# A change to a kernel

A Trainium2 kernel in raw Bass. Each change is traced through the code before it is run; then its result is given, and at the end why.

## The inputs

From the reference program:

~~~python
kernel_name = 'mk_hybrid_d1_jaxref_r4_156df9'
~~~

The reference program's inputs, by name, type and shape:

~~~text
L0_attn_a_x: float32 [2, 2048, 256]
L0_attn_a_Wq: float32 [16, 256, 16]
L0_attn_a_Wk: float32 [16, 256, 16]
L0_attn_a_Wv: float32 [16, 256, 16]
L0_attn_b_in_proj_w: float32 [8, 1024, 256]
L0_attn_b_conv_w: float32 [8, 512, 1, 4]
L0_attn_b_conv_b: float32 [8, 512]
L0_attn_b_out_proj_w: float32 [8, 256, 512]
L0_attn_b_router_w1: float32 [128, 256]
L0_attn_b_router_w2: float32 [8, 128]
L0_ffn_weight: float32 [256, 256]
~~~

## The kernel

This version passes the check below. Parts that the changes do not touch are left out, as marked.

~~~python
from contextlib import ExitStack
import numpy as np
import concourse.bass as bass
from concourse import mybir
F32 = mybir.dt.float32
F32R = mybir.dt.float32r
BF16 = mybir.dt.bfloat16
ALU = mybir.AluOpType
ACT = mybir.ActivationFunctionType
AX = mybir.AxisListType
P = 128
BATCH, SEQ, EMB = 2, 2048, 256
TOK = BATCH * SEQ
TILES = TOK // P
SBLK = TOK // 512
KC = EMB // P
HEADS, DH = 16, 16
GRP = 4
NGRP = HEADS // GRP
QBLK = SEQ // 512
KTILES = SEQ // P
EXPERTS, INNER, TAPS, RH = 8, 512, 4, 128
CCH = INNER // P
EPS = 1e-5
SCORE_SCALE = float(DH) ** -0.5
NEG = -1e30
SPLIT_Q = (0, 0, 0, 1, 1, 2)
SPLIT_K = (0, 1, 2, 0, 1, 0)
QK_ROWS = DH * len(SPLIT_Q)
MAX_ROWS = 3 * GRP
S_ROWS = QK_ROWS + MAX_ROWS
class Chain:
    def __init__(self, eng, sem, base=0):
        self.eng, self.sem, self.base, self.n = eng, sem, base, 0
    def __call__(self, ins):
        ins.then_inc(self.sem, 1)
        self.n += 1
        self.eng.wait_ge(self.sem, self.base + self.n)
def pipeline(eng, step):
    with eng.Fori(0, SBLK // 2 - 2) as h:
        for j in range(2):
            step(h * 2 + j, j, 3)
    for i in range(SBLK - 4, SBLK):
        step(i, i % 2, SBLK - 1 - i)
class NormBuffers:
    def __init__(self, env, keep):
        sem = env["sem"]
        self.stats = keep("stats", [P, 2, 4, 6])
        self.mean, self.var, self.diff, self.shift = (keep(n, [P, 2, 4]) for n in ("mean", "var", "diff", "shift"))
        self.rstd, self.root, self.sq, self.hv = (keep(n, [P, 2, 4]) for n in ("rstd", "root", "sq", "hv"))
        self.values = {"eps": EPS, "half": 0.5, "quarter": 0.25, "per_emb": 1.0 / EMB, "minus_half": -0.5,
                       "three_halves": 1.5, "zero": 0.0}
        self.const = {n: keep("n_" + n, [P, 4]) for n in self.values}
        self.xn = keep("xn", [P, 2, 4, EMB])
        self.counted = sem("norm_counted")
        self.root_chain, self.root_done = sem("norm_root_chain"), sem("norm_root_done")
        self.normed, self.transposed, self.set = sem("norm_normed"), sem("norm_transposed"), sem("norm_set")
    def constants(self, pool):
        pool.sem_inc(self.root_done, 2)
        pool.sem_inc(self.normed, 2)
        for name, value in self.values.items():
            pool.memset(self.const[name][:], value).then_inc(self.set, 1)
        pool.wait_ge(self.set, len(self.values))
class Norm:
    def __init__(self, env, name, number, on_act=False):
        sem = env["sem"]
        self.env, self.res, self.b, self.base, self.on_act = env, env["res"], env["norm"], number * SBLK, on_act
        self.high_done_s, self.low_done_s = sem(name + "_n_high"), sem(name + "_n_low")
    def place(self, sb, ps, used=None, per=1, outputs=None):
        self.used, self.per, self.outputs = used, per, outputs
        if outputs is None:
            self.xt_hi = sb("xt_hi", [P, 2, KC, 512], F32R)
            self.xt_lo = sb("xt_lo", [P, 2, KC, 512], F32R)
        self.ps_t = ps("ps_t", [P, KC, 512])
    def hi(self, i, j):
        return self.xt_hi[:, j] if self.outputs is None else self.outputs[0][:, :, bass.ds(i * 512, 512)]
    def lo(self, i, j):
        return self.xt_lo[:, j] if self.outputs is None else self.outputs[1][:, :, bass.ds(i * 512, 512)]
    def moments(self, dve, i, j):
        dve.wait_ge(self.b.root_done, i + self.base + 1)
        for t in range(4):
            ins = dve.bn_stats(self.b.stats[:, j, t], self.res[:, i * 4 + t, :])
        ins.then_inc(self.b.counted, 1)
    def root_of(self, pool, i, j):
        s = self.b
        link = Chain(pool, s.root_chain, (i + self.base) * 9)
        c, st = s.const, s.stats[:, j]
        mean, var, diff, y, sq, hv = (b[:, j] for b in (s.mean, s.var, s.diff, s.root, s.sq, s.hv))
        rstd, shift = s.rstd[:, j], s.shift[:, j]
        pool.wait_ge(s.counted, i + self.base + 1)
        pool.wait_ge(s.normed, i + self.base + 1)
        pool.tensor_tensor(mean, st[:, :, 1], st[:, :, 4], ALU.add)
        pool.tensor_tensor(diff, st[:, :, 1], st[:, :, 4], ALU.subtract)
        link(pool.tensor_tensor(var, st[:, :, 2], st[:, :, 5], ALU.add))
        pool.tensor_tensor(mean, mean, c["half"][:], ALU.mult)
        pool.tensor_tensor(diff, diff, diff, ALU.mult)
        link(pool.tensor_tensor(var, var, c["per_emb"][:], ALU.mult))
        pool.tensor_tensor(diff, diff, c["quarter"][:], ALU.mult)
        link(pool.tensor_tensor(var, var, c["eps"][:], ALU.add))
        link(pool.tensor_tensor(var, var, diff, ALU.add))
        pool.tensor_tensor(hv, var, c["minus_half"][:], ALU.mult)
        link(pool.tensor_tensor(y, var, c["minus_half"][:], ALU.pow))
        link(pool.tensor_tensor(sq, y, y, ALU.mult))
        link(pool.tensor_tensor(sq, sq, hv, ALU.mult))
        link(pool.tensor_tensor(sq, sq, c["three_halves"][:], ALU.add))
        pool.tensor_tensor(shift, c["zero"][:], mean, ALU.subtract)
        link(pool.tensor_tensor(rstd, y, sq, ALU.mult))
        pool.tensor_tensor(shift, shift, rstd, ALU.mult).then_inc(s.root_done, 1)
    def apply(self, eng, i, j, on_act=False):
        s = self.b
        eng.wait_ge(s.root_done, i + self.base + 1 + 2)
        eng.wait_ge(s.transposed, i + self.base + 1)
        for t in range(4):
            out, x, rstd = s.xn[:, j, t], self.res[:, i * 4 + t, :], s.rstd[:, j, t:t + 1]
            if on_act:
                ins = eng.activation(out, x, ACT.Identity, bias=s.shift[:, j, t:t + 1], scale=rstd)
            else:
                ins = eng.tensor_scalar(out, x, s.mean[:, j, t:t + 1], rstd, ALU.subtract, ALU.mult)
        ins.then_inc(s.normed, 1)
    def begin(self, dve, ready):
        for i in range(2):
            ready(i)
            self.moments(dve, i, i)
        if not self.on_act:
            self.apply(dve, 0, 0)
        ready(2)
        self.moments(dve, 2, 0)
        if not self.on_act:
            self.apply(dve, 1, 1)
        self.low(dve, 0, 0)
    def begin_act(self, act):
        if self.on_act:
            self.apply(act, 0, 0, True)
            self.apply(act, 1, 1, True)
        self.high(act, 0, 0)
    def turn(self, pe, i, j):
        pe.wait_ge(self.b.normed, i + self.base + 1 + 2)
        pe.wait_ge(self.low_done_s, i + 1)
        for c in range(KC):
            for t in range(4):
                ins = pe.transpose(self.ps_t[:, c, t * P:(t + 1) * P], self.b.xn[:, j, t, c * P:(c + 1) * P],
                                   self.env["ident"][:])
        ins.then_inc(self.b.transposed, 1)
    def high(self, act, i, j):
        act.wait_ge(self.b.transposed, i + self.base + 1 + 2)
        if self.used is not None:
            act.wait_ge(self.used, (i + 1) * self.per)
        act.activation(self.hi(i, j), self.ps_t[:], ACT.Copy).then_inc(self.high_done_s, 1)
    def low(self, dve, i, j):
        dve.wait_ge(self.high_done_s, i + 1)
        dve.tensor_tensor(self.lo(i, j), self.ps_t[:], self.hi(i, j).bitcast(F32), ALU.subtract)\
           .then_inc(self.low_done_s, 1)
    def wait_parts(self, pe, i):
        pe.wait_ge(self.low_done_s, i + 1 + 1)
def load_rows(eng, env, qk_parts, b, g, t):
    buf, split = ((env["q"][b], SPLIT_Q), (env["k"][b], SPLIT_K))[t]
    for r, p in enumerate(split):
        src = qk_parts[t, p, bass.ts(g, GRP * DH), b * SEQ:(b + 1) * SEQ]
        eng.dma_start(buf[DH * r:DH * (r + 1)], src.rearrange("(j d) t -> d j t", d=DH))\
           .then_inc(env["qk_loaded"][b], 16)
def load_qk(sp, env, qk_parts, b, g):
    for t in range(2):
        load_rows(sp, env, qk_parts, b, g, t)
def phase_project(nc, env, consts, x, wq_t, wk_t, wv_t, wf_t, qk_parts):
    with ExitStack() as ctx:
        def sb(name, shape, dt=F32):
            return ctx.enter_context(nc.sbuf_tensor("pj_" + name, shape, dt))
        def ps(name, shape):
            return ctx.enter_context(nc.psum_tensor("pj_" + name, shape, F32))
        def sem(name):
            return env["sem"]("pj_" + name)
        res, v_all = env["res"], env["v_all"]
        part = sb("part", [P, 2, 4, 3, 512], BF16)
        w_raw = sb("w_raw", [P, 3, KC, EMB])
        w_hi = sb("w_hi", [P, 3, KC, EMB], F32R)
        w_lo = sb("w_lo", [P, 3, KC, EMB], F32R)
        rest = sb("rest", [P, 4, 512])
        ps_p = ps("ps_p", [P, 6, 512])
        f_raw, below = sb("f_raw", [P, KC, EMB]), sb("below", [P, KC, EMB])
        absum, abcopy, half, nhalf = (sb(n, [P, 1]) for n in ("absum", "abcopy", "half", "neg_half"))
        w_tern, scale = env["w_tern"], env["scale"]
        loaded_x = [sem(f"loaded_x{n}") for n in ("0", "1", "2", "_rest")]
        loaded_w, loaded_c = sem("loaded_w"), env["const_loaded"]
        w_hi_done, w_lo_done = sem("w_hi"), sem("w_lo")
        projected, first_done, rest_done, mid_done, low_done = (
            sem("projected"), sem("first"), sem("rest"), sem("mid"), sem("low"))
        norm = Norm(env, "pj", 0)
        norm.place(sb, ps, projected, 6)
        v_done, stored = sem("v_done"), env["stored"]
        f_loaded, f_summed, f_total, f_chain = sem("f_loaded"), sem("f_summed"), sem("f_total"), sem("f_chain")
        with nc.Block() as block:
            @block.sync
            def _(sp):
                for j in range(2):
                    sp.sem_inc(stored[j], 64)
                xv = x.rearrange("b (n p) d -> p (b n) d", p=P)
                def load_x(s):
                    sp.dma_start(res[:, 4 * s:4 * s + 4, :], xv[:, 4 * s:4 * s + 4, :]).then_inc(loaded_x[min(s, 3)], 16)
                load_x(0)
                for s, w in enumerate((wq_t, wk_t, wv_t)):
                    sp.dma_start(w_raw[:, s], w.rearrange("(c p) n -> p c n", p=P)).then_inc(loaded_w, 16)
                load_x(1)
                for name, (src, _, _) in consts.items():
                    sp.dma_start(env[name][:], src).then_inc(env["const_loaded"], 16)
                for s in range(2, SBLK):
                    load_x(s)
                sp.dma_start(f_raw[:], wf_t.rearrange("(c p) n -> p c n", p=P)).then_inc(f_loaded, 16)
                def step(i, p, left):
                    for j in range(4):
                        dst = qk_parts[j // 2, :, (j % 2) * P:(j % 2 + 1) * P, bass.ds(i * 512, 512)]
                        sp.wait_ge(low_done, i * 4 + j + 1 + 4)
                        sp.dma_start(dst.rearrange("a p t -> p a t"), part[:, p, j]).then_inc(stored[p], 16)
                    if left == SBLK // 2 - 3:
                        for j in range(2):
                            sp.wait_ge(stored[j], (SBLK // 2 // 2) * 64 + 64)
                        load_rows(sp, env, qk_parts, 0, 0, 0)
                pipeline(sp, step)
            @block.scalar
            def _(act):
                act.sem_inc(v_done, 2)
                act.wait_ge(loaded_w, 48)
                act.activation(w_hi[:], w_raw[:], ACT.Copy).then_inc(w_hi_done, 1)
                norm.begin_act(act)
                def step(i, p, left):
                    if left > 0:
                        norm.high(act, i + 1, 1 - p)
                    act.wait_ge(stored[p], (i - p) * 32 + 64)
                    for j in range(4):
                        act.wait_ge(projected, i * 6 + j + 1 + 12)
                        act.activation(part[:, p, j, 0], ps_p[:, j], ACT.Copy).then_inc(first_done, 1)
                    for j in range(2):
                        act.wait_ge(projected, i * 6 + j + 5 + 12)
                        act.activation(v_all[:, bass.ds(i * 4 + 2 * j, 2), :, :].rearrange("p a h d -> p (a h d)"),
                                       ps_p[:, 4 + j], ACT.Copy).then_inc(v_done, 1)
                    for j in range(4):
                        act.wait_ge(rest_done, i * 4 + j + 1 + 4)
                        act.activation(part[:, p, j, 1], rest[:, j], ACT.Copy).then_inc(mid_done, 1)
                    if left == SBLK // 2 - 3:
                        for j in range(2):
                            act.wait_ge(stored[j], (SBLK // 2 // 2) * 64 + 64)
                        load_rows(act, env, qk_parts, 0, 0, 1)
                pipeline(act, step)
            @block.gpsimd
            def _(pool):
                pool.sem_inc(low_done, 4)
                norm.b.constants(pool)
                for i in range(3):
                    norm.root_of(pool, i, i % 2)
                def step(i, p, left):
                    if left > 2:
                        norm.root_of(pool, i + 3, 1 - p)
                    for j in range(4):
                        pool.wait_ge(mid_done, i * 4 + j + 1)
                        pool.tensor_tensor(part[:, p, j, 2], rest[:, j], part[:, p, j, 1], ALU.subtract)\
                            .then_inc(low_done, 1)
                pipeline(pool, step)
            @block.vector
            def _(dve):
                dve.sem_inc(rest_done, 4)
                def ready(i):
                    dve.wait_ge(loaded_x[i], 16)
                    if i == 2:
                        dve.wait_ge(w_hi_done, 1)
                        dve.tensor_tensor(w_lo[:], w_raw[:], w_hi[:].bitcast(F32), ALU.subtract).then_inc(w_lo_done, 1)
                norm.begin(dve, ready)
                dve.wait_ge(loaded_x[3], 16 * (SBLK - 3))
                def step(i, p, left):
                    if left > 1:
                        norm.apply(dve, i + 2, p)
                    if left > 0:
                        norm.low(dve, i + 1, 1 - p)
                    for j in range(4):
                        dve.wait_ge(first_done, i * 4 + j + 1)
                        dve.wait_ge(low_done, i * 4 + j + 1)
                        dve.tensor_tensor(rest[:, j], ps_p[:, j], part[:, p, j, 0], ALU.subtract).then_inc(rest_done, 1)
                        if j == 1 and left > 2:
                            norm.moments(dve, i + 3, 1 - p)
                pipeline(dve, step)
                link = Chain(dve, f_chain)
                dve.wait_ge(f_loaded, 16)
                link(dve.tensor_reduce(absum[:], f_raw[:], AX.XY, ALU.add, apply_absolute_value=True))
                dve.tensor_copy(abcopy[:], absum[:]).then_inc(f_summed, 1)
                dve.wait_ge(f_total, 1)
                link(dve.tensor_scalar(scale[:], norm.ps_t[:, 0, 0:1], 1.0 / (EMB * EMB), EPS, ALU.mult, ALU.max))
                link(dve.tensor_scalar(half[:], scale[:], 0.5, None, ALU.mult))
                link(dve.tensor_scalar(nhalf[:], scale[:], -0.5, None, ALU.mult))
                link(dve.tensor_scalar(below[:], f_raw[:], nhalf[:, 0:1], None, ALU.is_lt))
                dve.scalar_tensor_tensor(out=w_tern[:], in0=f_raw[:], scalar=half[:, 0:1], in1=below[:],
                                         op0=ALU.is_gt, op1=ALU.subtract)
            @block.tensor
            def _(pe):
                pe.sem_inc(norm.low_done_s, 1)
                pe.sem_inc(norm.b.transposed, 2)
                pe.sem_inc(projected, 12)
                pe.wait_ge(loaded_c, env["const_dmas"] * 16)
                norm.turn(pe, 0, 0)
                pe.wait_ge(w_lo_done, 1)
                def step(i, p, left):
                    if left > 0:
                        norm.turn(pe, i + 1, 1 - p)
                    norm.wait_parts(pe, i)
                    hi, lo = norm.xt_hi[:, p], norm.xt_lo[:, p]
                    for j in range(4):
                        pe.wait_ge(rest_done, i * 4 + j + 1)
                        n = 0
                        for c in range(KC):
                            cols = slice((j % 2) * P, (j % 2 + 1) * P)
                            for a, b in ((w_hi, hi), (w_hi, lo), (w_lo, hi)):
                                ins = pe.matmul(ps_p[:, j], a[:, j // 2, c, cols], b[:, c],
                                                start=(n == 0), stop=(n == 3 * KC - 1))
                                n += 1
                        ins.then_inc(projected, 1)
                    for j in range(2):
                        pe.wait_ge(v_done, i * 2 + j + 1)
                        for t in range(2):
                            n = 0
                            tok = slice((2 * j + t) * P, (2 * j + t + 1) * P)
                            for c in range(KC):
                                for a, b in ((hi, w_hi), (lo, w_hi), (hi, w_lo)):
                                    ins = pe.matmul(ps_p[:, 4 + j, t * EMB:(t + 1) * EMB], a[:, c, tok], b[:, 2, c],
                                                    start=(n == 0), stop=(n == 3 * KC - 1))
                                    n += 1
                        ins.then_inc(projected, 1)
                pipeline(pe, step)
                pe.wait_ge(norm.low_done_s, SBLK + 1)
                pe.wait_ge(f_summed, 1)
                pe.matmul(norm.ps_t[:, 0, 0:1], env["ones"][:], abcopy[:], start=True, stop=True).then_inc(f_total, 1)
NORM_AHEAD = {66: [("moments", 0, 0)], 68: [("moments", 0, 1)], 70: [("apply", 0, 0)], 72: [("moments", 0, 2)],
              74: [("apply", 0, 1)]}
LEAD = 32
def attention_blocks():
    return [(b, q) for b in range(BATCH) for q in range(QBLK)]
def max_stream():
    out = []
    for b, q in attention_blocks():
        block = [("max", b, q, qt, pair, ch) for qt in range(4) for pair in range(GRP // 2) for ch in range(q + 1)]
        out += [(step, step is block[-1]) for step in block]
    return out
def with_lifts(stream):
    out, pending, wait = [], None, 0
    for step, last in stream:
        out.append(step)
        if pending:
            wait += 1
            if wait == 2:
                out.append(("lift",) + pending)
            elif wait == 3:
                out.append(("place",) + pending)
                pending = None
        if last:
            out.append(("negate",) + step[1:3])
            pending, wait = step[1:3], 0
    if pending:
        out += [("lift",) + pending, ("place",) + pending]
    return out
def attention_prologue():
    return with_lifts(max_stream()[:LEAD])
def attention_order(final):
    stream = max_stream()
    stream = with_lifts(stream[LEAD:] + ([] if final else stream[:LEAD]))
    tiles = [(b, q, u) for b, q in attention_blocks() for u in range(4 * (q + 1))]
    per_batch = len(tiles) // BATCH
    last_block = per_batch - 4 * QBLK
    early = 2 * per_batch + 4 - LEAD
    order = []
    at = made = 0
    for x, (b, q, u) in enumerate(tiles):
        y = x % per_batch + 1
        if y <= last_block:
            target = early * y // last_block
        else:
            target = early + (2 * per_batch - early) * (y - last_block) // (per_batch - last_block)
        target += (x // per_batch) * 2 * per_batch
        mine = []
        while at < len(stream) and (made < target or stream[at][0] != "max"):
            mine.append(stream[at])
            made += stream[at][0] == "max"
            at += 1
        cut = 1
        before = 2 if mine else 3
        order += [("score", b, q, u, h) for h in range(before)] + mine[:cut]
        if x:
            order.append(("value",) + tiles[x - 1])
        order += [("score", b, q, u, h) for h in range(before, GRP)]
        if x and tiles[x - 1][:2] != tiles[x][:2]:
            order.append(("copy",) + tiles[x - 1][:2])
        turn = x > 1 and tiles[x - 2][:2] != tiles[x - 1][:2]
        if turn:
            order.append(("turn",) + tiles[x - 2][:2])
        order += mine[cut:]
        if turn:
            order.append(("add",) + tiles[x - 2][:2])
        if final and x in NORM_AHEAD:
            order += NORM_AHEAD[x]
    order += [("value",) + tiles[-1], ("copy",) + tiles[-1][:2], ("turn",) + tiles[-1][:2], ("add",) + tiles[-1][:2]]
    return order
def phase_attention(nc, env, qk_parts, max_rows, following):
    with ExitStack() as ctx:
        def sb(name, shape, dt=F32):
            return ctx.enter_context(nc.sbuf_tensor("at_" + name, shape, dt))
        sem = env["sem"]
        ident, identb, mask_q, mask_k = env["ident"], env["identb"], env["mask_q"], env["mask_k"]
        res, v_all = env["res"], env["v_all"]
        env["k"].append(sb("k1", [S_ROWS, GRP, SEQ], BF16))
        env["q"].append(sb("q1", [S_ROWS, GRP, SEQ], BF16))
        kb, qb = env["k"], env["q"]
        vb = [sb(f"v{b}", [P, KTILES, GRP, 32]) for b in range(BATCH)]
        probs = sb("probs", [P, 2, GRP, 512])
        o_t = sb("o_t", [P, 512])
        mx = sb("mx", [P, 2, 4, GRP, QBLK])
        nm = sb("nm", [P, 4, GRP])
        nm_r = sb("nm_r", [P, 4, GRP])
        nm3 = sb("nm3", [P, 4, 3, GRP], BF16)
        zero = sb("zero", [P, 4, GRP])
        lift_row = sb("lift_row", [P, 512], BF16)
        rden = sb("rden", [P, 4, GRP])
        gain = sb("gain", [P, 4, GRP, DH])
        S_BANKS = 3
        ps_s = ctx.enter_context(nc.psum_tensor("at_ps_s", [P, S_BANKS, 512], F32))
        ps_m = ctx.enter_context(nc.psum_tensor("at_ps_m", [P, 2, 2, 512], F32))
        ps_o = ctx.enter_context(nc.psum_tensor("at_ps_o", [P, 512], F32))
        prologue, loop_order, final_order = attention_prologue(), attention_order(False), attention_order(True)
        kinds = [o[0] for o in loop_order]
        n_score, n_value, n_block = kinds.count("score"), kinds.count("value"), BATCH * QBLK
        SLOT_KINDS = ("max", "lift", "turn")
        n_pro = sum(o[0] in SLOT_KINDS for o in prologue)
        pro_lifts = sum(o[0] == "lift" for o in prologue)
        n_slot = sum(k in SLOT_KINDS for k in kinds)
        assert n_pro % 2 == 0 and n_slot % 2 == 0 and n_score % GRP == 0 and n_value % 2 == 0
        qk_loaded = env["qk_loaded"]
        v_copied = [sem(f"at_v_copied{b}") for b in range(BATCH)]
        rows_set, v_ones = sem("at_rows_set"), sem("at_v_ones")
        scored, exped, valued = sem("at_scored"), sem("at_exped"), sem("at_valued")
        slot_made, slot_read = sem("at_slot_made"), sem("at_slot_read")
        negated, nm_ready, lift_chain, placed = sem("at_negated"), sem("at_nm_ready"), sem("at_lift_chain"), sem("at_placed")
        o_copied, added, turn_chain = sem("at_o_copied"), sem("at_added"), sem("at_turn_chain")
        QK_DMAS = 2 * len(SPLIT_Q)
        slot_b = [ps_m[:, k, 0, 0:256].bitcast(BF16) for k in range(2)]
        def tiles_through(b, q):
            blocks = attention_blocks()
            return sum(4 * (x[1] + 1) for x in blocks[:blocks.index((b, q)) + 1])
        def item_end(b, g):
            return g * n_value - (BATCH - 1 - b) * (n_value // BATCH)
        with nc.Block() as block:
            @block.sync
            def _(sp):
                for j in range(2):
                    sp.wait_ge(env["stored"][j], (SBLK // 2 + 1) * 64)
                load_qk(sp, env, qk_parts, 1, 0)
                for b in range(BATCH):
                    sp.dma_start(kb[b][QK_ROWS:S_ROWS], max_rows).then_inc(rows_set, 16)
                with sp.Fori(1, NGRP) as g:
                    for b in range(BATCH):
                        sp.wait_ge(valued, item_end(b, g))
                        load_qk(sp, env, qk_parts, b, g)
            @block.gpsimd
            def _(pool):
# ... lines 458 to 462 left out
                def copy_v(b, g, t):
                    at = bass.ds(g * (GRP * DH) + (b * KTILES + t) * HEADS * DH, GRP * DH)
                    return pool.tensor_copy(vb[b][:, t, :, 0:DH], v_flat[:, at].rearrange("p (h d) -> p h d", h=GRP))
                def cut_max(n):
                    link = Chain(pool, lift_chain, n * 3)
                    pool.wait_ge(negated, n + 1)
                    link(pool.tensor_tensor(nm3[:, :, 0], nm[:], zero[:], ALU.add))
                    link(pool.tensor_tensor(nm_r[:], nm[:], nm3[:, :, 0], ALU.subtract))
                    link(pool.tensor_tensor(nm3[:, :, 1], nm_r[:], zero[:], ALU.add))
                    pool.tensor_tensor(nm3[:, :, 2], nm_r[:], nm3[:, :, 1], ALU.subtract).then_inc(nm_ready, 1)
# ... lines 473 to 477 left out
                def turn(g, order):
                    n_lift = v = 0
                    for step in order:
# ... lines 481 to 484 left out
                        elif kind == "value":
                            t, odd = divmod(v % (n_value // BATCH), 2)
                            if t < KTILES and odd and (order is loop_order or b == 0):
                                if t == 0:
                                    pool.wait_ge(valued, g * n_value + v)
# ... lines 490 to 499 left out
            def _(pe):
                def max_step(step, slot, g, ahead):
                    _, b, q, qt, pair, ch = step
                    if (qt, pair, ch) == (0, 0, 0) and q == 0:
                        pe.wait_ge(qk_loaded[b], (g + 1 + ahead) * QK_DMAS * 16)
                    diag = ch == q
# ... lines 506 to 515 left out
                def lift(slot, n):
                    pe.wait_ge(nm_ready, n + 1)
                    for qt in range(4):
                        ins = pe.transpose(slot_b[slot][QK_ROWS:S_ROWS, qt * P:(qt + 1) * P],
                                           nm3[:, qt].rearrange("p a h -> p (a h)"), identb[:])
                    ins.then_inc(slot_made, 1)
                pe.sem_inc(exped, 2)
                k = n_lift = 0
                for step in prologue:
                    if step[0] in SLOT_KINDS and k >= 2:
                        pe.wait_ge(slot_read, k - 1)
                    if step[0] == "max":
# ... lines 528 to 533 left out
                def turn(g, order):
                    s = k = v = n_lift = n_turn = 0
                    for step in order:
# ... lines 537 to 539 left out
                        if kind == "score":
                            u, h = step[3:]
                            if u == 0 and h == 0:
                                pe.wait_ge(placed, g * n_block + b * QBLK + q + 2)
                            pe.wait_ge(exped, g * n_score + max(s, min(s + 1, 2)))
# ... lines 545 to 556 left out
                        elif kind == "value":
                            u = step[3]
                            if u == 0 and q == 0:
                                pe.wait_ge(v_copied[b], g + 1)
                                pe.wait_ge(v_ones, BATCH + 1)
                            if u == 0 and (b or q):
                                pe.wait_ge(o_copied, g * n_block + b * QBLK + q)
                            pe.wait_ge(exped, g * n_score + GRP * (v + 1) + 2)
# ... lines 565 to 586 left out
            def _(act):
                def turn(g, order):
                    s = n = k = 0
                    turn_slot = 0
                    for step in order:
                        kind, b, q = step[:3]
                        if kind == "score":
                            u, h = step[3:]
                            act.wait_ge(scored, g * n_score + s + 1)
                            unit = s // GRP
                            if unit >= 2 and h == 0:
                                act.wait_ge(valued, g * n_value + unit - 1)
                            width = 512 - max(u - 4 * q, 0) * P
# ... lines 600 to 616 left out
                def max_step(step, slot, made):
                    _, b, q, qt, pair, ch = step
                    dve.wait_ge(slot_made, made + 1)
                    width = (qt + 1) * P if ch == q else 512
                    dve.tensor_reduce(mx[:, q % 2, qt, 2 * pair:2 * pair + 2, ch], ps_m[:, slot, :, 0:width],
                                      AX.X, ALU.max).then_inc(slot_read, 1)
                def negate(q, made):
                    dve.wait_ge(slot_read, made)
                    dve.tensor_reduce(nm[:], mx[:, q % 2, :, :, 0:q + 1], AX.X, ALU.max, negate=True)\
                       .then_inc(negated, 1)
                def fetch(slot, n, made):
                    dve.wait_ge(slot_made, made + 1)
                    dve.wait_ge(placed, n + 1)
                    dve.tensor_copy(lift_row[QK_ROWS:S_ROWS, :], slot_b[slot][QK_ROWS:S_ROWS, :]).then_inc(slot_read, 1)
                def place(b, q, made):
                    dve.wait_ge(slot_read, made)
                    dve.tensor_copy(qb[b][QK_ROWS:S_ROWS, :, q * 512:(q + 1) * 512],
                                    lift_row[QK_ROWS:S_ROWS, :].unsqueeze(1).to_broadcast([MAX_ROWS, GRP, 512]))\
                       .then_inc(placed, 1)
# ... lines 636 to 689 left out
def transposed_block(res, s):
    return res[:, bass.ts(s, 4), :].rearrange("p t d -> p (t d)").rearrange("p (c q) -> p c q", c=KC)
def phase_ffn(nc, env, name, norm, following=None, out=None):
    with ExitStack() as ctx:
        def sb(n, shape, dt=F32):
            return ctx.enter_context(nc.sbuf_tensor(f"{name}_{n}", shape, dt))
        def ps(n, shape):
            return ctx.enter_context(nc.psum_tensor(f"{name}_{n}", shape, F32))
        def sem(n):
            return env["sem"](f"{name}_{n}")
# ... lines 700 to 702 left out
        made, added = sem("made"), sem("added")
        turned, joined, stored = sem("turned"), sem("joined"), sem("stored")
        untranspose = following is None
        norm.place(sb, ps, made)
        with nc.Block() as block:
            @block.sync
            def _(sp):
                if out is not None:
                    ov = out.rearrange("b (n p) d -> p (b n) d", p=P)
                    with sp.Fori(0, SBLK) as s:
                        sp.wait_ge(added, s + 1 + 1)
                        sp.dma_start(ov[:, bass.ts(s, 4), :], res[:, bass.ts(s, 4), :]).then_inc(stored, 16)
                    sp.wait_ge(stored, SBLK * 16)
            @block.scalar
            def _(act):
# ... lines 718 to 724 left out
                def step(i, p, left):
                    if left > 0:
                        norm.high(act, i + 1, 1 - p)
                    if left > 1:
                        norm.apply(act, i + 2, p, True)
                    elif following:
                        following.apply(act, i + 2 - SBLK, p, True)
                pipeline(act, step)
            @block.gpsimd
            def _(pool):
                if untranspose:
                    for i in range(3):
                        norm.root_of(pool, i, i % 2)
                def step(i, p, left):
                    if left > 2:
                        norm.root_of(pool, i + 3, 1 - p)
                    elif following:
                        following.root_of(pool, i + 3 - SBLK, 1 - p)
                pipeline(pool, step)
# ... lines 744 to 746 left out
                def ready(i):
                    dve.wait_ge(joined, i + 1)
# ... lines 749 to 753 left out
                def step(i, p, left):
                    if left > 2:
                        norm.moments(dve, i + 3, 1 - p)
                    elif following:
                        dve.wait_ge(added, i + 3 - SBLK + 1 + 1)
                        following.moments(dve, i + 3 - SBLK, 1 - p)
                    if left > 0:
                        norm.low(dve, i + 1, 1 - p)
                    dve.wait_ge(made, i + 1 + 2)
                    r = res[:, bass.ds(i * 4, 4), :]
                    dve.scalar_tensor_tensor(out=r, in0=ps_f[:], scalar=scale[:, 0:1], in1=r,
                                             op0=ALU.mult, op1=ALU.add).then_inc(added, 1)
# ... lines 766 to 794 left out
WIN, WOUT = KC * 2 * INNER, CCH * EMB
PIECES = SBLK - 2
PIECE = (WIN + WOUT) // PIECES
def load_weights(sp, env, win_t, wout_t, e):
    w_raw = env["w_raw"]
    sp.dma_start(w_raw[:, 0:WIN].rearrange("p (c n) -> p c n", c=KC),
                 win_t[bass.ds(e, 1)].rearrange("a (c p) n -> p (a c) n", p=P)).then_inc(env["w_loaded"], 16)
    sp.dma_start(w_raw[:, WIN:].rearrange("p (c n) -> p c n", c=CCH),
                 wout_t[bass.ds(e, 1)].rearrange("a (c p) n -> p (a c) n", p=P)).then_inc(env["w_loaded"], 16)
def phase_router(nc, env, norm, w1_t, w2_t, win_t, wout_t):
    with ExitStack() as ctx:
        def sb(n, shape, dt=F32):
            return ctx.enter_context(nc.sbuf_tensor("rt_" + n, shape, dt))
        def ps(n, shape):
            return ctx.enter_context(nc.psum_tensor("rt_" + n, shape, F32))
        def sem(n):
            return env["sem"]("rt_" + n)
# ... lines 812 to 839 left out
            def _(sp):
                sp.dma_start(w1_raw[:], w1_t.rearrange("(c p) n -> p c n", p=P)).then_inc(loaded, 16)
                sp.dma_start(w2[:], w2_t).then_inc(loaded, 16)
                load_weights(sp, env, win_t, wout_t, 0)
            @block.gpsimd
            def _(pool):
                pool.iota(idx[:], pattern=[[0, TILES], [1, EXPERTS]], base=0, channel_multiplier=0,
                          allow_small_or_imprecise_dtypes=True).then_inc(idx_done, 1)
                def step(i, p, left):
                    if left > 2:
                        norm.root_of(pool, i + 3, 1 - p)
                pipeline(pool, step)
                pool.wait_ge(env["w_hi_done"], PIECES)
                pool.tensor_tensor(env["w_lo"][:, 0], env["w_raw"][:], env["w_hi"][:, 0].bitcast(F32), ALU.subtract)\
                    .then_inc(env["w_lo_done"], PIECES)
# ... lines 855 to 860 left out
                def move(i, p):
                    src = res[:].rearrange("p t d -> p (t d)")[:, bass.ds(i * (4 * EMB), 4 * EMB)]
                    act.activation(res_cur[:, p].rearrange("p t d -> p (t d)"), src, ACT.Copy).then_inc(moved, 1)
# ... lines 864 to 866 left out
                def step(i, p, left):
                    if left > 0:
                        norm.high(act, i + 1, 1 - p)
                    act.wait_ge(hidden, i + 1)
                    act.wait_ge(logit, i + 1)
                    act.wait_ge(turned, i + 2)
                    act.activation(rh[:, p], ps_r[:], ACT.Silu).then_inc(silu_done, 1)
                    if left > 0:
                        move(i + 1, 1 - p)
                    act.wait_ge(turned, i + 1 + 2)
                    act.activation(transposed_block(res, i), ps_b[:], ACT.Copy).then_inc(kept, 1)
# ... lines 878 to 888 left out
                def step(i, p, left):
                    if left > 1:
                        norm.apply(dve, i + 2, p)
                    if left > 2:
                        norm.moments(dve, i + 3, 1 - p)
                    if left > 0:
                        norm.low(dve, i + 1, 1 - p)
# ... lines 896 to 898 left out
                def wide(a):
                    return a[:].unsqueeze(2).to_broadcast([P, TILES, EXPERTS])
                def pick(out, top):
                    link(dve.tensor_reduce(top[:], lg[:], AX.X, ALU.max))
                    link(dve.tensor_tensor(out[:], lg[:], wide(top), ALU.not_equal))
                    link(dve.scalar_tensor_tensor(out=out[:], in0=out[:], scalar=float(EXPERTS), in1=idx[:],
                                                  op0=ALU.mult, op1=ALU.add))
                    link(dve.tensor_reduce(m2[:], out[:], AX.X, ALU.min))
                    link(dve.tensor_tensor(out[:], out[:], wide(m2), ALU.is_equal))
# ... lines 908 to 960 left out
def phase_mixture(nc, env, win_t, conv_w, conv_b, wout_t, comb_t, keep_hist):
    with ExitStack() as ctx:
        def sb(n, shape, dt=F32):
            return ctx.enter_context(nc.sbuf_tensor("mx_" + n, shape, dt))
        def ps(n, shape):
            return ctx.enter_context(nc.psum_tensor("mx_" + n, shape, F32))
        def sem(n):
            return env["sem"]("mx_" + n)
        res, ht_hi, ht_lo = env["res"], env["ht_hi"], env["ht_lo"]
        HIST = TAPS - 1
        ACT_BUFS = 4
# ... lines 972 to 985 left out
        def w_in(buf, par, c, col):
            at = c * 2 * INNER + col
            return buf[:, par, at:at + P]
        def w_out(buf, par, ch, half):
            at = WIN + ch * EMB + half * P
            return buf[:, par, at:at + P]
# ... lines 992 to 998 left out
        CH_E = SBLK * CCH
        def walk(eng):
            yield 0, 0, 0, 0, 0, None
            with eng.Fori(0, EXPERTS // 2) as pair:
                for par in range(2):
                    e = pair * 2 + par
                    if par:
                        yield 1, e, 0, 0, e * SBLK, 0
                    yield par, e, 1, 1, e * SBLK + 1, par
                    with eng.Fori(1, SBLK // 2) as half:
                        for j in range(2):
                            yield par, e, half * 2 + j, j, e * SBLK + half * 2 + j, par
                yield 0, e + 1, 0, 0, (e + 1) * SBLK, 1
        with nc.Block() as block:
            @block.sync
            def _(sp):
# ... lines 1015 to 1023 left out
                def refill(e, last):
                    sp.wait_ge(w_lo_done, (e + 1) * PIECES)
                    load_weights(sp, env, win_t, wout_t, e if last else e + 1)
                def load_comb(e, s, j):
                    sp.wait_ge(weighted, e * SBLK + s + 1)
                    src = comb_t[bass.ds(s * 4, 4), bass.ds(e, 1), :].rearrange("a e t -> e a t")
                    sp.dma_start(comb[:, j].rearrange("p (a t) -> p a t", a=4), src.to_broadcast([P, 4, P]))\
                      .then_inc(comb_loaded[j], 16)
                def turn(pair, last):
                    for par in range(2):
                        e = pair * 2 + par
                        load_comb(e, 1, 1)
                        with sp.Fori(1, SBLK // 2) as half:
                            for j in range(2):
                                load_comb(e, half * 2 + j, j)
                        if par and last:
                            break
                        refill(e + 1, last)
                        load_comb(e + 1, 0, 0)
# ... lines 1043 to 1048 left out
            def _(pe):
                pe.sem_inc(o_made, ACT_BUFS)
                def gated_in(par, e, s, j, n, c):
                    k = n * CCH + c
                    if s is not None and c == 0:
                        pe.wait_ge(w_lo_done, (e + 1) * PIECES)
                    tok = bass.ds(s * 512, 512)
# ... lines 1056 to 1064 left out
                def project_out(par, j, n, c):
                    k = n * CCH + c
                    pe.wait_ge(lo_done, k + 1 + 2)
                    if c == 0:
                        pe.wait_ge(weighted, n + 1)
                    for half in range(KC):
                        hi, lo = (w_out(w, par, c, half) for w in (w_hi, w_lo))
                        for i, (a, b) in enumerate(((hi, act_hi), (hi, act_lo), (lo, act_hi))):
                            ins = pe.matmul(ps_o[:, j, half], a, b[:, c], start=(c == 0 and i == 0),
                                            stop=(c == CCH - 1 and i == 2))
                    ins.then_inc(o_made, 1)
                for par, e, s, j, n, prev in walk(pe):
# ... lines 1077 to 1085 left out
            def _(act):
# ... lines 1087 to 1089 left out
                def silu(n, c):
                    k = n * CCH + c
                    act.wait_ge(tap, (k + 1) * TAPS)
                    act.wait_ge(lo_done, k + 1)
                    act.activation(act_x[:, c % 2], conv[:, c % 2], ACT.Silu).then_inc(silu_done, 1)
                def cut(n, c):
                    k = n * CCH + c
                    act.wait_ge(mul_done, k + 1 + 2)
                    act.wait_ge(o_made, k + 1)
                    act.activation(act_hi[:, c], act_x[:, c % 2], ACT.Copy).then_inc(hi_done, 1)
                for par, e, s, j, n, prev in walk(act):
                    if isinstance(s, int) and s == 1:
                        act.wait_ge(w_loaded, (e + 2) * 32)
                        act.wait_ge(o_made, e * CH_E + ACT_BUFS)
                    for c in range(CCH):
# ... lines 1105 to 1113 left out
                        elif prev is not None:
                            silu(n - 1, CCH - 1)
                        if c == 1 and not isinstance(s, int):
                            at = bass.ds(s * PIECE - 2 * PIECE, PIECE)
                            act.activation(w_hi[:, 1 - par, at], w_raw[:, at], ACT.Copy).then_inc(w_hi_done, 1)
# ... lines 1119 to 1123 left out
            def _(dve):
# ... lines 1125 to 1137 left out
                    def w(i):
                        return cw[:, bass.ds(e, 1), c, i:i + 1].rearrange("p a b -> p (a b)")
# ... lines 1140 to 1147 left out
                def multiply(n, c):
                    k = n * CCH + c
                    dve.wait_ge(silu_done, k + 1 + 2)
                    dve.wait_ge(gated, k + 1 + 2)
                    dve.tensor_tensor(act_x[:, c % 2], act_x[:, c % 2], gate[:, c % 2], ALU.mult).then_inc(mul_done, 1)
                def weigh(j, n):
                    dve.wait_ge(o_made, (n + 1) * CCH + ACT_BUFS)
                    dve.wait_ge(added, n + 1)
                    dve.tensor_tensor(part[:], ps_o[:, j], comb[:, j].unsqueeze(1).to_broadcast([P, KC, 512]),
                                      ALU.mult).then_inc(weighted, 1)
                for par, e, s, j, n, prev in walk(dve):
                    for c in range(CCH):
# ... lines 1160 to 1162 left out
                        elif prev is not None:
                            multiply(n - 1, CCH - 1)
                        if c == CCH - 1 and prev is not None:
                            dve.wait_ge(comb_loaded[1 - j], (n + j) * 8)
                            weigh(1 - j, n - 1)
            @block.gpsimd
            def _(pool):
                pool.sem_inc(lo_done, 2)
                pool.sem_inc(added, 1)
                def low(n, c):
                    k = n * CCH + c
                    pool.wait_ge(hi_done, k + 1)
                    pool.tensor_tensor(act_lo[:, c], act_x[:, c % 2], act_hi[:, c].bitcast(F32), ALU.subtract)\
                        .then_inc(lo_done, 1)
                def accumulate(s, n):
                    pool.wait_ge(weighted, n + 1 + 2)
                    r = res[:, bass.ds(s * 4, 4), :].rearrange("p t d -> p (t d)")
                    pool.tensor_tensor(r, r, part[:].rearrange("p c q -> p (c q)"), ALU.add).then_inc(added, 1)
                for par, e, s, j, n, prev in walk(pool):
                    for c in range(CCH):
                        if c > 1:
                            low(n, c - 2)
                        elif prev is not None:
                            low(n - 1, c + 2)
                        if c == 2 and not isinstance(s, int):
                            at = bass.ds(s * PIECE - 2 * PIECE, PIECE)
                            pool.wait_ge(w_hi_done, (e + 1) * PIECES + s - 1)
                            pool.tensor_tensor(w_lo[:, 1 - par, at], w_raw[:, at], w_hi[:, 1 - par, at].bitcast(F32),
                                               ALU.subtract).then_inc(w_lo_done, 1)
                    if prev is not None:
                        if isinstance(s, int) and s == 0:
                            accumulate(SBLK - 1, n - 1)
                        else:
                            accumulate(s - 1, n - 1)
def transformer(nc, x, wq_t, wk_t, wv_t, win_t, conv_w, conv_b, wout_t, w1_t, w2_t, wf_t,
                identity, identity_b, mask_q, mask_k, max_rows, ones, keep_hist, out):
    qk_parts = nc.dram_tensor("qk_parts", [2, 3, EMB, TOK], BF16, kind="Internal").ap()
    comb_t = nc.dram_tensor("comb_t", [TILES, EXPERTS, P], F32, kind="Internal").ap()
    with ExitStack() as ctx:
        def keep(name, shape, dt=F32):
            return ctx.enter_context(nc.sbuf_tensor("sb_" + name, shape, dt))
        env = {"sem": lambda name: ctx.enter_context(nc.semaphore(name))}
# ... lines 1205 to 1214 left out
        with ExitStack() as attention:
            env["v_all"] = attention.enter_context(nc.sbuf_tensor("v_all", [P, TILES, HEADS, DH], F32))
            for name in ("k", "q"):
                env[name] = [attention.enter_context(nc.sbuf_tensor(f"at_{name}0", [S_ROWS, GRP, SEQ], BF16))]
            env["qk_loaded"] = [env["sem"](f"qk_loaded{b}") for b in range(BATCH)]
            env["stored"] = [env["sem"](f"qk_stored{j}") for j in range(2)]
            phase_project(nc, env, consts, x, wq_t, wk_t, wv_t, wf_t, qk_parts)
            phase_attention(nc, env, qk_parts, max_rows, norm_f1)
        phase_ffn(nc, env, "f1", norm_f1, norm_rt)
        with ExitStack() as mixture:
            def for_mixture(name, shape, dt=F32):
                return mixture.enter_context(nc.sbuf_tensor(name, shape, dt))
# ... lines 1227 to 1235 left out
def kernel(L0_attn_a_x, L0_attn_a_Wq, L0_attn_a_Wk, L0_attn_a_Wv, L0_attn_b_in_proj_w, L0_attn_b_conv_w,
# ... lines 1237 to 1240 left out
    def heads_out(w):
        return np.ascontiguousarray(np.asarray(w).transpose(1, 0, 2).reshape(EMB, HEADS * DH))
    def t(w):
        return np.ascontiguousarray(np.swapaxes(np.asarray(w), -1, -2))
    def channels(w, *inner):
        return np.ascontiguousarray(np.moveaxis(np.asarray(w).reshape(EXPERTS, CCH, P, *inner), 2, 0))
# ... lines 1247 to 1264 left out
    args = {n: nc.dram_tensor(n, a.shape, mybir.dt.from_np(a.dtype), kind="ExternalInput").ap() for n, a in arrays.items()}
    out = nc.dram_tensor("out", (BATCH, SEQ, EMB), F32, kind="ExternalOutput").ap()
# ... lines 1267 to 1269 left out
~~~

## The check

Each version is built for the chip and then run in the instruction-level simulator with its race detector on. The run must end, and the outputs must be finite and agree with the reference within bounds. A version can fail by a data race, a semaphore race, a deadlock, NaN or inf, wrong values, a read of memory that it has not written, or a refusal by the build. The simulator fills memory that was never written with NaN and refuses most reads of bytes that still belong to an earlier tile.

## Change 1, to the kernel above

~~~diff
--- before.py
+++ after.py
@@ -210,9 +210,9 @@
                         dst = qk_parts[j // 2, :, (j % 2) * P:(j % 2 + 1) * P, bass.ds(i * 512, 512)]
                         sp.wait_ge(low_done, i * 4 + j + 1 + 4)
                         sp.dma_start(dst.rearrange("a p t -> p a t"), part[:, p, j]).then_inc(stored[p], 16)
-                    if left == SBLK // 2 - 3:
+                    if left == SBLK // 2 - 1:
                         for j in range(2):
-                            sp.wait_ge(stored[j], (SBLK // 2 // 2) * 64 + 64)
+                            sp.wait_ge(stored[j], (SBLK // 2) * 32 + 64)
                         load_rows(sp, env, qk_parts, 0, 0, 0)
                 pipeline(sp, step)
             @block.scalar
@@ -235,9 +235,9 @@
                     for j in range(4):
                         act.wait_ge(rest_done, i * 4 + j + 1 + 4)
                         act.activation(part[:, p, j, 1], rest[:, j], ACT.Copy).then_inc(mid_done, 1)
-                    if left == SBLK // 2 - 3:
+                    if left == SBLK // 2 - 1:
                         for j in range(2):
-                            act.wait_ge(stored[j], (SBLK // 2 // 2) * 64 + 64)
+                            act.wait_ge(stored[j], (SBLK // 2) * 32 + 64)
                         load_rows(act, env, qk_parts, 0, 0, 1)
                 pipeline(act, step)
             @block.gpsimd
~~~

### Trace

1. Hunk by hunk.
   - Hunk 1, `sync` step of `phase_project`: the guard goes from `left == SBLK // 2 - 3` to `left == SBLK // 2 - 1`, and the wait on `stored[j]` from `(SBLK // 2 // 2) * 64 + 64` to `(SBLK // 2) * 32 + 64`. It governs `load_rows(..., 0, 0, 0)`, which reads `qk_parts`, writes `env["q"][0]` and increments `qk_loaded[0]`.
   - Hunk 2, `scalar` step: the same two edits, governing `load_rows(..., 0, 0, 1)` into `env["k"][0]`.

2. Constants. `TOK` = 4096 and `SBLK` = 4096 // 512 = 8, so `SBLK // 2` = 4. The old guard is `left == 1`, the new one `left == 3`. The old threshold is 2*64 + 64 = 192, and the new one is 4*32 + 64 = 192. The threshold is therefore unchanged; only the place of the wait moves.

3. What does 192 mean? `sp.sem_inc(stored[j], 64)` gives each semaphore 64 at the start. Each block adds four DMAs of 16, that is 64, to `stored[p]` with p = i % 2. Then 192 on `stored[0]` means blocks 0 and 2, and 192 on `stored[1]` means blocks 1 and 3. Those four blocks are tokens 0 to 2047, which is batch 0 and exactly what `load_rows` reads with b = 0. The count is right for its purpose.

4. Which trips meet `left == 3`? `pipeline` runs `with eng.Fori(0, SBLK // 2 - 2)`, so h = 0, 1, and its body calls `step(h * 2 + j, j, 3)` for j = 0, 1. The literal 3 is passed as `left` there. The tail is `for i in range(4, 8)` with left = 3, 2, 1, 0. The old guard fired once, at i = 6. The new guard is true at i = 4 and also in both emitted steps of the loop body, which cover i = 0, 1, 2, 3. The guard is a Python test made while the body is traced, so the waits and the loads sit inside the hardware loop.

5. First trip on SP, h = 0, j = 0, i = 0, p = 0. The queue waits for `low_done` >= 5, 6, 7, 8 and issues four stores that add to `stored[0]`.
   - Can these waits be met? `low_done` starts at 4, and pool adds one after each `mid_done` increment.
   - Act increments `mid_done` in its own step 0, before its new guarded block. Its entry wait is `stored[0]` >= (0 - 0)*32 + 64 = 64, which the initial increment gives.
   - DVE has `first_done` from act, and its `low_done` waits of 1 to 4 are covered by the initial 4.
   - The four stores therefore go out, and `stored[0]` reaches 64 + 64 = 128.

6. Next on SP in the same trip comes the guarded block, where the inner `for j in range(2)` starts with `stored[0]` >= 192. The value is 128 once every store of block 0 has landed. Who can add the other 64? The printed increments of `stored` are the initial `sp.sem_inc` and the `.then_inc(stored[p], 16)` in this same `sync` step. Attention only waits on it: `sp.wait_ge(env["stored"][j], (SBLK // 2 + 1) * 64)`. The next increment of `stored[0]` belongs to block 2, issued by SP in trip h = 1, behind this wait. SP waits on itself, and the wait can never end.

7. Could another queue release it? Act's own step 0 ends with the same wait for 192 on `stored[0]`, so act also stops after step 0. It issues no stores to `qk_parts`, so it contributes nothing. PE, DVE and pool then run out of input: PE's v work and `high` for later blocks come from act, DVE's step 1 needs `first_done` >= 5 from act's step 1, and pool needs `mid_done` >= 5 from the same place. All five engines stop.

8. Remaining places, briefly. Had the block been passable, `load_rows` would run five times per side and `qk_loaded[0]` would gain 5 * 96 from each instead of 96, overshooting PE's `qk_loaded` thresholds. Control never reaches that point. Does any access before the stop race? The engine work of step 0 is the same as before, and the new loads are behind the wait, so no read of unwritten `qk_parts` is issued. The operands of the moved DMAs are legal as before, since only their position changed, and no allocation is altered.

9. Weighing. The wait for 192 on `stored[0]` at i = 0 has only 128 available, and the missing increments stand behind it on the same queue. That holds on every schedule and comes ahead of the count excess in step 8. The forecast is a hang in the first block of the projection.

Verdict before the run: it deadlocks (chance of passing: 2 in 100).

### Result

The version deadlocked.

~~~text
DeadlockException: Deadlock detected!
simulate(): machine quiescent with 22 timeline(s) still parked — deadlock:
  Core 0: SP waits for an instruction of its own.
  The program has branches, so an instruction said to be still to come may never run.
  Core 0: SP is stuck at I-113 (EventSemaphore, just before kernel.py:159): qk_stored0 (Sem115) is 128 and must be >= 192. SP I-87 (DMACopy, 
~~~

## Trying a fix

Steps 4 and 6 found it: the message's `qk_stored0` at 128, needing 192, is SP's wait in trip i = 0; its text after I-87 is cut. `left == SBLK // 2 - 1` must fire only in the unrolled tail, on SP and on act.

~~~diff
--- before.py
+++ after.py
@@ -211,5 +211,5 @@
                         sp.wait_ge(low_done, i * 4 + j + 1 + 4)
                         sp.dma_start(dst.rearrange("a p t -> p a t"), part[:, p, j]).then_inc(stored[p], 16)
-                    if left == SBLK // 2 - 1:
+                    if isinstance(i, int) and left == SBLK // 2 - 1:
                         for j in range(2):
                             sp.wait_ge(stored[j], (SBLK // 2) * 32 + 64)
@@ -236,5 +236,5 @@
                         act.wait_ge(rest_done, i * 4 + j + 1 + 4)
                         act.activation(part[:, p, j, 1], rest[:, j], ACT.Copy).then_inc(mid_done, 1)
-                    if left == SBLK // 2 - 1:
+                    if isinstance(i, int) and left == SBLK // 2 - 1:
                         for j in range(2):
                             act.wait_ge(stored[j], (SBLK // 2) * 32 + 64)
~~~

In the loop `i` is built from the loop index and is no int, so each load runs once, at i = 4, and `qk_loaded[0]` gains 192. Blocks 0 to 3 are then issued. The new risk is block 4 adding to `stored[0]` beside the wait for 192; act's entry wait for 192 at i = 4 orders those increments after the counted ones. Block 5 follows the wait on `stored[1]`. A pass is likely. Chance of passing: 92 in 100.

The patched version passed the check.

The run confirms that the patched version ends and agrees with the reference in the simulator; it was not run on a chip. The patch cures the fault and keeps the earlier loads at i = 4, with the waits at full count. Nothing of the change's purpose is given up. Both queues were patched together, so neither hunk is proven alone.

## Why change 1 failed

A wait can end only if the increments it needs are issued ahead of it, or by another queue at a point that does not need the wait to end. The stores that raise `stored` are all SP's own. Before the change the guard meant left 1, which the loop's literal 3 never equals, so the wait stood only in the tail at i = 6.

A chip would hang too: the hang page of the Trainium skill names unsatisfiable semaphore waits as a cause.

The trace in hindsight. The forecast was right. Step 4 decided it by finding the literal 3 inside the loop body, and step 6 closed it by placing the missing increments behind the wait.

Step 8 names a second fault, five runs of `load_rows` per side: four in the loop (two trips of two steps) plus i = 4, each 6 * 16 = 96. The recount holds, but no run reached it. The patched version does not have it, since its guard is true only at i = 4. The result settles that the hang comes first.

To carry over. When a build-time guard inside a step shared by a hardware loop and an unrolled tail is moved, evaluate it with the constants the loop passes, and check that every increment its waits need is issued ahead of them on that queue, or by another queue at a point that does not need those waits to end.
